# A change to a kernel

A Trainium2 kernel in raw Bass. Each change is traced through the code before it is run; then its result is given, and at the end why.

## The inputs

From the reference program:

~~~python
kernel_name = 'mk_vit_tower_postln_d1_tok_img1024_r4_b4d672'
~~~

The reference program's inputs, by name, type and shape:

~~~text
x: float32 [128, 3, 84, 84]
L0_tok_pixel_masks: float32 [4, 1, 168, 168]
L0_tok_conv_w: float32 [256, 3, 14, 14]
L0_tok_class_emb: float32 [256]
L0_tok_la_ln_q_g: float32 [256]
L0_tok_la_ln_q_b: float32 [256]
L0_tok_la_wq: float32 [256, 256]
L0_tok_la_ln_kv_g: float32 [256]
L0_tok_la_ln_kv_b: float32 [256]
L0_tok_la_wkv: float32 [256, 512]
L0_tok_la_proj_w: float32 [256, 256]
L0_tok_la_proj_b: float32 [256]
L0_tok_ga_ln_q_g: float32 [256]
L0_tok_ga_ln_q_b: float32 [256]
L0_tok_ga_wq: float32 [256, 256]
L0_tok_ga_ln_kv_g: float32 [256]
L0_tok_ga_ln_kv_b: float32 [256]
L0_tok_ga_wkv: float32 [256, 512]
L0_tok_ga_proj_w: float32 [256, 256]
L0_tok_ga_proj_b: float32 [256]
L0_tok_mod_w: float32 [256, 256]
L0_tok_mod_b: float32 [256]
L0_attn_Wq: float32 [256, 256]
L0_attn_bq: float32 [256]
L0_attn_Wk: float32 [256, 256]
L0_attn_bk: float32 [256]
L0_attn_Wv: float32 [256, 256]
L0_attn_bv: float32 [256]
L0_attn_rel_emb: float32 [16, 1023]
L0_ffn_W1: float32 [8, 256, 1024]
L0_ffn_b1: float32 [8, 1024]
L0_ffn_W2: float32 [8, 1024, 256]
L0_ffn_b2: float32 [8, 256]
L0_ffn_Wg: float32 [256, 8]
L0_ffn_bg: float32 [8]
~~~

## The kernel

This version passes the check below. Parts that the changes do not touch are left out, as marked.

~~~python
from contextlib import ExitStack
import concourse.bass as bass
from concourse import mybir
ALU = mybir.AluOpType
ACT = mybir.ActivationFunctionType
F32 = mybir.dt.float32
F32R = mybir.dt.float32r
U32 = mybir.dt.uint32
AX_X = mybir.AxisListType.X
EPS = 1e-5
def build(nc, x, conv_w, class_emb, q_g, q_b, wq, kv_g, kv_b, wkv, proj_w, proj_b, gq_g, gq_b, gwq,
          gkv_g, gkv_b, gwkv, gproj_w, gproj_b, mod_w, mod_b, aWq, abq, aWk, abk, aWv, abv, rel,
          W1, b1, W2, b2, Wg, bg, out):
    B, CIN, IMG, _ = x.shape
    C = conv_w.shape[0]
    PS = conv_w.shape[2]
    P = 128
    KC = C // P
    GRID = IMG // PS
    CS = 3
    NW = (GRID // CS) ** 2
    NP = CS * CS
    NT = NW * NP
    H8 = 8
    DH = C // H8
    T = NW + 1
    H16 = rel.shape[0]
    DK = C // H16
    E, _, HID = W1.shape
    J = HID // P
# ... lines 31 to 33 left out
    K = CL * PS
    NK = -(-LINES // CL)
    START = [min(k * CL, LINES - CL) for k in range(NK)]
    OVER = ((NK - 1) * CL - START[-1]) * PS
    CW = C + 2
# ... lines 39 to 46 stand in the diff
            return ctx.enter_context(nc.sbuf_tensor(name, shape, dt))
        def sem(name):
            return ctx.enter_context(nc.semaphore(name))
        psum = ctx.enter_context(nc.psum_tensor("psum", [P, 8, 512], F32))
        PATCH_BANK = (0, 1, 2)
# ... lines 52 to 57 stand in the diff
        ident = sb("ident", [P, P])
        minus_half = sb("minus_half", [P, 16])
        iota8i = sb("iota8i", [P, E], mybir.dt.int32)
        iota8 = sb("iota8", [P, E])
        wg_sb = sb("wg_sb", [P, KC, E])
# ... lines 63 to 72 left out
        rel_rows = sb("rel_rows", [P, H16, 2 * T - 1])
        conv_mean = sb("conv_mean", [P, 2, NK])
        sumsq = sb("sumsq", [P, NW, NP + 1])
        var_eps = sb("var_eps", [P, NW, NP + 1])
        rstd = sb("rstd", [P, NW, NP + 1])
# ... lines 78 to 80 left out
        bn = sb("bn", [P, T, 6])
        mv = sb("mv", [P, T, 2])
        ve = sb("ve", [P, T])
        rs = sb("rs", [P, T])
        gprob = sb("gprob", [P, NW, H8])
        gscore = sb("gscore", [P, 3, NW, H8])
        gstat = sb("gstat", [P, 3, H8])
# ... lines 88 to 93 stand in the diff
        lines = sbt("lines", [P, CS, LINES, IMG])
        patches = sbt("patches", [P, 3, LINES * PS])
# ... lines 96 to 127 left out
        def sbs(name, shape, dt=F32):
            return start_memory.enter_context(nc.sbuf_tensor(name, shape, dt))
# ... lines 130 to 137 left out
        prod = sbt("prod", [P, NP, C])
# ... lines 139 to 143 left out
        w1_hi, w1_lo, w2_hi, w2_lo = [], [], [], []
        for u in range(2):
# ... lines 146 to 155 stand in the diff
        xt_lo = sb("xt_lo", [P, KC, TOK], F32R)
        g8 = sb("g8", [P, 6, T, E])
        gt = sb("gt", [P, 10, T])
        top_at = sb("top_at", [P, T, E], U32)
        gates = sb("gates", [P, T, E])
        gates_t = sb("gates_t", [E, T, P])
        acc = sb("acc", [P, T, C])
# ... lines 163 to 197 left out
        turn_lo_done = sem("turn_lo_done")
        projected = sem("projected")
# ... lines 200 to 206 stand in the diff
        pool_weighed = sem("pool_weighed")
        shifted = sem("shifted")
        exp_done = sem("exp_done")
        probs_done = sem("probs_done")
        agg_done = sem("agg_done")
        local_done = sem("local_done")
        kvln_done = sem("kvln_done")
        class_ln_done = sem("class_ln_done")
# ... lines 215 to 222 stand in the diff
        xt_split = sem("xt_split")
        gate_scored = sem("gate_scored")
        gates_done = sem("gates_done")
        gates_turned = sem("gates_turned")
        gates_t_copied = sem("gates_t_copied")
        gate_bias_done = sem("gate_bias_done")
        gate_bias_used = sem("gate_bias_used")
# ... lines 230 to 236 left out
        acc_ready = sem("acc_ready")
# ... lines 238 to 240 left out
        RED, QUERY, SCORE, WEIGH, SUM, PROJ, LOCAL, MOD, GKV, TOKEN, GSCORE, QKV, QKVB = (
            10, 11, 13, 16, 18, 21, 23, 24, 25, 26, 27, 27, 29)
# ... lines 243 to 249 stand in the diff
                     (("query", QUERY), ("proj", PROJ), ("mod", MOD), ("gkv", GKV), ("qkv", QKV))
                     if s == NP * w + at]
            if s == CLASSQ:
                found.append(("gquery", 0))
            if s == CLASSO:
# ... lines 255 to 271 left out
        def copied(kind, w, part=0):
            return result_order.index((kind, w, part)) + 1
        def slot_of(t):
            w, n = divmod(t, NP)
            return n // CS, ((w % 2) * CS + n % CS) * PS
        VAR_ORDER = [found for s in range(STEPS) for found in
# ... lines 278 to 292 stand in the diff
        block = ctx.enter_context(nc.Block())
        @block.sync
        def _(sp):
# ... lines 296 to 299 left out
            def load(dst, src, which):
                sp.dma_start(dst, src).then_inc(which, 16)
# ... lines 302 to 340 left out
        def piece(j):
            if j < J // 2:
                k, h = divmod(j, J // 2 // KC)
                wide = HID * KC // (J // 2)
                cut = slice(h * wide, (h + 1) * wide)
# ... lines 346 to 349 left out
        def _(act):
# ... lines 351 to 379 left out
            def copy_result(kind, w, part):
                i = result_order.index((kind, w, part))
                act.wait_ge(projected, i + 1)
                src = psum[:, RESULT_BANK[i % 2], :]
# ... lines 384 to 404 left out
            for s in range(STEPS):
                if s < NT:
                    patch_highs(s)
                if s == 0:
                    act.wait_ge(kv_bias_made, 1)
                    nc.scalar.activation(kv_bias[:], psum[:, RESULT_BANK[1], :], ACT.Copy).then_inc(kv_bias_copied, 1)
# ... lines 411 to 422 left out
                for w in range(NW):
                    if s == NP * w + SCORE + 2:
                        act.wait_ge(shifted, w + 1)
                        nc.scalar.activation(score[:, 2], score[:, 1], ACT.Exp).then_inc(exp_done, 1)
                if SPLIT0 <= s < SPLIT0 + J:
# ... lines 428 to 430 left out
                    nc.scalar.activation(hi(0), raw, ACT.Copy).then_inc(w_hi_done, 1)
                if s == GATT:
                    act.wait_ge(shifted, NW + 1)
# ... lines 434 to 444 stand in the diff
            nc.scalar.activation(gt[:, 6], gt[:, 5], ACT.Exp).then_inc(exp_done, 1)
            def relu(e, j):
# ... lines 447 to 453 left out
            def split_high(e, u, j):
# ... lines 455 to 459 left out
                nc.scalar.activation(hi(u), raw, ACT.Copy).then_inc(w_hi_done, 1)
            def expert(e, u, more):
                for j in range(J):
                    relu(e, j)
                    if more:
                        split_high(e + 1, 1 - u, j)
# ... lines 466 to 471 left out
        def _(pe):
            pe.wait_ge(ident_made, 1)
            pe.wait_ge(first_loaded, 16)
            for k in range(NK):
                for h in range(KC):
                    last = nc.tensor.transpose(psum[0:K, k, h * P:(h + 1) * P],
# ... lines 478 to 482 left out
            def kv_bias_product():
                pe.wait_ge(kvb_widened, 1)
                pe.wait_ge(wkv_loaded, 16)
                for k in range(KC):
                    last = nc.tensor.matmul(psum[:, RESULT_BANK[1], :], kvb_wide[:, k, :], wkv_raw[:, k, :],
                                            start=(k == 0), stop=(k == KC - 1))
                last.then_inc(kv_bias_made, 1)
            def turn_patches(t):
                pe.wait_ge(patches_gathered, t + 1)
                for g, (a, b) in enumerate(GROUPS):
# ... lines 493 to 497 left out
                    for k in range(a, b):
                        last = nc.tensor.transpose(psum[0:K, bank, (k - a) * P:(k - a + 1) * P],
                                                   patches[:, t % 3, START[k] * PS:START[k] * PS + K], ident[:])
                    last.then_inc(patch_turned, 1)
            def convolve(t):
# ... lines 503 to 512 left out
                for m, (p, w) in enumerate(passes):
                    last = nc.tensor.matmul(dst, p, w, start=(m == 0), stop=(m == len(passes) - 1))
                last.then_inc(conv_done, 1)
            def turn(item):
# ... lines 517 to 522 left out
                if kind == "kv":
                    pe.wait_ge(cen_copied, w + 1)
                    src = cen[:, w % CEN_RING, 0:C]
                elif kind == "query":
                    pe.wait_ge(redln_done, w + 1)
                    src = redln[:]
                elif kind == "proj":
                    pe.wait_ge(agg_done, w + 1)
                    src = agg[:]
                elif kind == "mod":
                    pe.wait_ge(local_done, w + 1)
                    src = local[:, w % 2, :]
                elif kind == "gkv":
                    pe.wait_ge(kvln_done, w + 1)
                    src = kvln[:]
                elif kind == "gquery":
                    pe.wait_ge(class_ln_done, 1)
                    src = class_ln[:]
                elif kind == "gproj":
                    pe.wait_ge(gagg_done, 1)
                    src = gagg[:]
                else:
                    pe.wait_ge(token_done, w + 1)
                    src = hs[:, w, :]
                for k in range(KC):
                    last = nc.tensor.transpose(psum[:, TURN_BANK, k * P:(k + 1) * P],
                                               src[:, k * P:(k + 1) * P], ident[:])
                last.then_inc(turned, 1)
            def project(kind, w, part):
# ... lines 552 to 578 left out
                for m, (p, m_w) in enumerate(passes):
                    last = nc.tensor.matmul(psum[:, bank, 0:width], p, m_w, start=(m == 0),
                                            stop=(m == len(passes) - 1))
                last.then_inc(projected, 1)
            for s in range(STEPS):
# ... lines 584 to 593 left out
                if 0 <= s - KV_LAG < NT:
                    project("kv", s - KV_LAG, 0)
                for kind, w in extras(s - 1):
                    project(kind, w, 0)
                    if kind == "qkv":
# ... lines 599 to 610 stand in the diff
            for i in range(T):
                for k in range(KC):
                    last = nc.tensor.matmul(psum[:, GATE_BANK, i * E:(i + 1) * E],
# ... lines 614 to 620 stand in the diff
                b = HIDDEN_BANK[j % 2]
                cut = slice(j * P, (j + 1) * P)
                passes = [(w, xt) for k in range(KC) for w, xt in
                          ((w1_hi[u][:, k, cut], xt_hi[:, k, :]), (w1_hi[u][:, k, cut], xt_lo[:, k, :]),
                           (w1_lo[u][:, k, cut], xt_hi[:, k, :]))]
                for m, (w, xt) in enumerate(passes):
                    for a in range(2):
                        last = nc.tensor.matmul(psum[:, b + a, 0:HALF], w, xt[:, a * HALF:(a + 1) * HALF],
                                                start=(m == 0), stop=(m == len(passes) - 1))
                last.then_inc(hidden_done, 1)
            def outer(e, u, j):
# ... lines 632 to 634 left out
                for i in range(T):
                    if j == 0 and i % 2 == 0:
                        pe.wait_ge(acc_ready, BANKS * e + i // 2 + 1)
                    dst = psum[:, EXPERT_BANK + i // 2, (i % 2) * C:(i % 2 + 1) * C]
                    cut = slice(i * P, (i + 1) * P)
                    passes = ((h_hi[:, j % 2, cut], w2_hi[u][:, j, :]), (h_hi[:, j % 2, cut], w2_lo[u][:, j, :]),
                              (h_lo[:, j % 2, cut], w2_hi[u][:, j, :]))
                    for m, (h, w) in enumerate(passes):
                        last = nc.tensor.matmul(dst, h, w, start=(j == 0 and m == 0 and i % 2 == 0),
                                                stop=(j == J - 1 and m == 2), skip_group_check=True)
                last.then_inc(hidden_used, 1)
            def turn_gates(tiles):
                for i in tiles:
                    last = nc.tensor.transpose(psum[0:E, GATE_BANK, (i % 4) * P:(i % 4 + 1) * P], gates[:, i, :],
                                               ident[:])
                last.then_inc(gates_turned, 1)
            def second_bias(tiles):
                for i in tiles:
# ... lines 653 to 671 stand in the diff
                    outer(e, u, j - 1)
                    beside(j)
                if more:
                    pe.wait_ge(w_lo_done, J * e + J + J // 2)
                    hidden(e + 1, 1 - u, 0)
                outer(e, u, J - 1)
            pe.wait_ge(w_lo_done, J // 2)
            hidden(0, 0, 0)
            with pe.Fori(0, E // 2 - 1) as i:
# ... lines 681 to 687 stand in the diff
            def link(ins):
                chain[0] += 1
                ins.then_inc(pool_chain, 1)
                pool.wait_ge(pool_chain, chain[0])
            link(nc.gpsimd.memset(ident[:], 0.0))
# ... lines 693 to 695 left out
            nc.gpsimd.iota(iota8i[:], pattern=[[1, E]], base=0, channel_multiplier=0).then_inc(consts_made, 1)
            pool.wait_ge(consts_made, 1)
            nc.gpsimd.tensor_copy(iota8[:], iota8i[:]).then_inc(consts_made, 1)
            def power(dst, src, done):
                nc.gpsimd.tensor_tensor(dst, src, minus_half[:, 0:src.shape[1]], ALU.pow).then_inc(done, 1)
# ... lines 701 to 721 left out
            for k in range(KC):
                last = nc.gpsimd.tensor_copy(kvb_wide[:, k, :], kvb_cols[:, k:k + 1].broadcast_to([P, P]))
            last.then_inc(kvb_widened, 1)
            for s in range(STEPS):
                if s + 1 < NT:
                    gather_patches(s + 1)
                if 0 <= s - 1 < NT:
                    sum_reduced(s - 1)
                for w in range(NW):
# ... lines 731 to 738 stand in the diff
                                                     mu9[:, w:w + 1], ALU.mult, ALU.add))
                        if w == 0:
                            pool.wait_ge(late_loaded, 16 * LATE)
                        nc.gpsimd.tensor_tensor(redp[:, w % 2, :], redp[:, w % 2, :], row["proj_b"][:], ALU.add
                                                ).then_inc(redp_done, 1)
                    if at == SCORE:
                        pool.wait_ge(result_copied, copied("query", w))
# ... lines 746 to 751 stand in the diff
                    if at == WEIGH:
                        pool.wait_ge(probs_done, w + 1)
                        nc.gpsimd.tensor_tensor(
                            prod[:, 6:9, :].rearrange("p n (h d) -> p n h d", h=H8),
                            kv[:, w % 2, 6:9, C:2 * C].rearrange("p n (h d) -> p n h d", h=H8),
                            probe[:, 1, 6:9, :].unsqueeze(3).broadcast_to([P, 3, H8, DH]), ALU.mult
                        ).then_inc(pool_weighed, 1)
# ... lines 759 to 764 stand in the diff
                if SPLIT0 <= s < SPLIT0 + J:
                    j = s - SPLIT0
# ... lines 767 to 784 stand in the diff
            chain = [0]
            def link(ins):
                chain[0] += 1
                return ins.then_inc(dve_chain, 1)
            def settle():
                dve.wait_ge(dve_chain, chain[0])
# ... lines 791 to 803 left out
            for k in range(NK):
                dve.wait_ge(conv_hi_done, k + 1)
                V.scalar_tensor_tensor(out=conv_lo[0:K, k, 0:C], in0=psum[0:K, k, 0:C],
                                       scalar=conv_mean[0:K, 1, k:k + 1], in1=conv_hi[0:K, k, 0:C].bitcast(F32),
                                       op0=ALU.add, op1=ALU.subtract).then_inc(conv_w_centred, 1)
# ... lines 809 to 812 left out
            def split_wkv():
# ... lines 814 to 818 left out
                for k in range(KC):
                    last = V.scalar_tensor_tensor(out=wkv_lo[:, k, :], in0=wkv_raw[:, k, :], scalar=kvg_cols[:, k:k + 1],
# ... lines 821 to 841 left out
            def layer_norm_stats(src, i):
# ... lines 843 to 846 left out
                V.tensor_scalar(ve[:, i:i + 1], mv[:, i, 1:2], EPS, None, ALU.add).then_inc(var_done, 1)
            def layer_norm(dst, src, i, gain, bias, done):
# ... lines 849 to 852 left out
                V.tensor_tensor(dst, work[:], bias, ALU.add).then_inc(done, 1)
            def reduced_query(w):
                dve.wait_ge(rstd_done, VAR_ORDER.index(("red", w)) + 1)
# ... lines 856 to 859 left out
                V.tensor_tensor(redln[:], work[:], row["q_b"][:], ALU.add).then_inc(redln_done, 1)
            def heads(ap):
                return ap.rearrange("p n (h d) -> p n h d", h=H8)
            def score_products(w, c):
# ... lines 864 to 866 left out
                else:
                    link(V.tensor_tensor(prod[:, n, :], kv[:, w % 2, n, 0:C],
                                         q_sb[:, w % 2, :].unsqueeze(1).broadcast_to([P, 3, C]), ALU.mult))
                    settle()
# ... lines 871 to 877 stand in the diff
                link(V.tensor_tensor(score[:, 0], score[:, 0], qbk[:].unsqueeze(1).broadcast_to([P, NP, H8]), ALU.add))
                settle()
                link(V.tensor_reduce(stat8[:, 0, :], score[:, 0].rearrange("p n h -> p h n"), AX_X, ALU.max))
                settle()
                V.tensor_tensor(score[:, 1], score[:, 0], stat8[:, 0, :].unsqueeze(1).broadcast_to([P, NP, H8]),
                                ALU.subtract).then_inc(shifted, 1)
            def softmax_weights(w):
                dve.wait_ge(exp_done, w + 1)
# ... lines 886 to 892 left out
                V.tensor_tensor(probe[:, 1], probe[:, 0], rstd[:, w, 0:NP].unsqueeze(2).broadcast_to([P, NP, H8]),
                                ALU.mult).then_inc(probs_done, 1)
            def weigh_values(w, c):
                n = slice(3 * c, 3 * c + 3)
                dve.wait_ge(probs_done, w + 1)
                link(V.tensor_tensor(heads(prod[:, n, :]), heads(kv[:, w % 2, n, C:2 * C]),
                                     probe[:, 1, n, :].unsqueeze(3).broadcast_to([P, 3, H8, DH]), ALU.mult))
            def sum_values(w, part):
                cut = slice(part * C // 2, (part + 1) * C // 2)
# ... lines 902 to 904 left out
                if part == 1:
                    settle()
                    V.tensor_tensor(agg[:], agg[:], kv_bias[:, C:2 * C], ALU.add).then_inc(agg_done, 1)
            def take_qkv(w):
                dve.wait_ge(result_copied, copied("qkv", w, 1))
# ... lines 910 to 915 stand in the diff
                if s == 0:
                    split_wkv()
                if 0 <= s - KV_LAG < NT:
                    turn_low(s - KV_LAG)
                if 0 <= s - 1 < NT:
# ... lines 921 to 924 left out
                if s == CLASSQ:
                    dve.wait_ge(rstd_done, VAR_ORDER.index(("class", 0)) + 1)
                    layer_norm(class_ln[:], row["class"][:], NW, row["gq_g"][:], row["gq_b"][:], class_ln_done)
                for w in range(NW):
                    at = s - NP * w
                    if at == RED:
                        dve.wait_ge(sumsq_done, NP * (w + 1))
                        dve.wait_ge(red_summed, NP * (w + 1))
# ... lines 933 to 936 left out
                        V.tensor_scalar(var_eps[:, w, NP:NP + 1], sumsq[:, w, NP:NP + 1], 1.0 / (C * NP * NP), EPS,
                                        ALU.mult, ALU.add).then_inc(var_done, 1)
# ... lines 939 to 982 left out
                if s == GATT:
# ... lines 984 to 986 left out
                    V.tensor_tensor(gscore[:, 1], gscore[:, 0], gstat[:, 0, :].unsqueeze(1).broadcast_to([P, NW, H8]),
                                    ALU.subtract).then_inc(shifted, 1)
                    dve.wait_ge(exp_done, NW + 1)
# ... lines 990 to 993 left out
                    V.tensor_tensor(gprob[:], gscore[:, 2], gstat[:, 2, :].unsqueeze(1).broadcast_to([P, NW, H8]),
                                    ALU.mult).then_inc(probs_done, 1)
                    dve.wait_ge(probs_done, NW + 1)
# ... lines 997 to 999 left out
                    V.tensor_reduce(gagg[:], prod[:, 0:NW, :].rearrange("p n c -> p c n"), AX_X, ALU.add
                                    ).then_inc(gagg_done, 1)
                if s == CLASSO + 2:
                    dve.wait_ge(result_copied, copied("gproj", 0))
                    link(V.tensor_tensor(work[:], res[:, 2, :], row["gproj_b"][:], ALU.add))
                    settle()
# ... lines 1006 to 1057 stand in the diff
                settle()
                for i in range(T):
                    link(V.bn_aggr(mv[:, i, :], bn[:, i, :]))
                settle()
                V.tensor_scalar(ve[:], mv[:, :, 1], EPS, None, ALU.add).then_inc(var_done, 1)
                dve.wait_ge(rstd_done, VAR_ORDER.index(which) + 1)
# ... lines 1064 to 1078 stand in the diff
                                 row["bg"][:].unsqueeze(1).broadcast_to(per_token), ALU.add))
            settle()
            link(V.tensor_reduce(gt[:, 0], g8[:, 0], AX_X, ALU.max))
            settle()
            V.tensor_tensor(g8[:, 1], g8[:, 0], gt[:, 0].unsqueeze(2).broadcast_to(per_token), ALU.subtract
                            ).then_inc(shifted, 1)
            dve.wait_ge(exp_done, NW + 3)
# ... lines 1086 to 1096 left out
            V.tensor_tensor(gt[:, 5], g8[:, 4, :, 1], g8[:, 4, :, 0], ALU.subtract).then_inc(shifted, 1)
            settle()
            link(V.tensor_copy(gt[:, 3:5], top_at[:, :, 0:2].rearrange("p t k -> p k t")))
            dve.wait_ge(exp_done, NW + 4)
# ... lines 1101 to 1112 left out
            V.tensor_tensor(gates[:], g8[:, 0], g8[:, 5], ALU.add).then_inc(gates_done, 1)
# ... lines 1114 to 1122 left out
            def split_low(e, u, j):
                raw, hi, lo = piece(j)
                dve.wait_ge(w_hi_done, J * e + j + 1)
                V.tensor_tensor(lo(u), raw, hi(u).bitcast(F32), ALU.subtract).then_inc(w_lo_done, 1)
            def add_expert(e):
                dve.wait_ge(hidden_used, J * e + J)
                dve.wait_ge(acc_ready, BANKS * e + BANKS)
                for i in range(T):
                    last = V.scalar_tensor_tensor(out=acc[:, i, :],
                                                  in0=psum[:, EXPERT_BANK + i // 2, (i % 2) * C:(i % 2 + 1) * C],
                                                  scalar=gates[:, i, bass.ds(e, 1)], in1=acc[:, i, :],
# ... lines 1134 to 1154 stand in the diff
                for j in range(1, J):
                    split_hidden(e, j)
                    if more:
                        split_low(e + 1, 1 - u, j)
# ... lines 1159 to 1172 stand in the diff
    "x", "L0_tok_conv_w", "L0_tok_class_emb", "L0_tok_la_ln_q_g", "L0_tok_la_ln_q_b", "L0_tok_la_wq",
    "L0_tok_la_ln_kv_g", "L0_tok_la_ln_kv_b", "L0_tok_la_wkv", "L0_tok_la_proj_w", "L0_tok_la_proj_b",
# ... lines 1175 to 1196 left out
~~~

## The check

Each version is built for the chip and then run in the instruction-level simulator with its race detector on. The run must end, and the outputs must be finite and agree with the reference within bounds. A version can fail by a data race, a semaphore race, a deadlock, NaN or inf, wrong values, a read of memory that it has not written, or a refusal by the build. The simulator fills memory that was never written with NaN and refuses most reads of bytes that still belong to an earlier tile.

## Change 1, to the kernel above

~~~diff
--- before.py
+++ after.py
@@ -39,8 +39,13 @@
     GROUPS = [(0, 3), (3, NK)]
     TOK = T * P
     HALF = TOK // 2
-    KV_LAG = 4
+    KV_LAG = 2
     CEN_RING = KV_LAG + 1
+    POOL_QUERIES = (1, 0)
+    DVE_QUERIES = (2, 3, 4)
+    PE_SUMS = (2, 1, 0)
+    DVE_SUMS = (3, 4)
+    XT_ORDER = (1, 2, 3, 4, 0)
     BANKS = -(-T // 2)
     with ExitStack() as ctx:
         def sb(name, shape, dt=F32):
@@ -52,6 +57,7 @@
         CONV_BANK = (3, 4)
         TURN_BANK = 5
         RESULT_BANK = (6, 7)
+        XT_BANK = (4, 5, 6)
         HIDDEN_BANK = (0, 2)
         EXPERT_BANK = 4
         GATE_BANK = 7
@@ -88,6 +94,7 @@
         hs = sb("hs", [P, T, C])
         aq = sb("aq", [P, T, C])
         akv = sb("akv", [P, T, 2 * C])
+        att_raw = sb("att_raw", [P, T, H16, T])
         tokenizer_memory = ExitStack()
         def sbt(name, shape, dt=F32):
             return tokenizer_memory.enter_context(nc.sbuf_tensor(name, shape, dt))
@@ -146,10 +153,10 @@
             for parts, name, shape in ((w1_hi, "w1_hi", [P, KC, HID]), (w1_lo, "w1_lo", [P, KC, HID]),
                                        (w2_hi, "w2_hi", [P, J, C]), (w2_lo, "w2_lo", [P, J, C])):
                 parts.append(sb(f"{name}{u}", shape, F32R))
-        att_prod = sb("att_prod", [P, 2, T, C])
+        att_prod = sb("att_prod", [P, T, T, C])
         att_s = sb("att_s", [P, 3, T, H16, T])
         att_m = sb("att_m", [P, 3, T, H16])
-        att_o = sb("att_o", [P, T, C])
+        att_o = sb("att_o", [P, len(DVE_SUMS), C])
         h1 = sb("h1", [P, T, C])
         xt_f = sb("xt_f", [P, KC, TOK])
         xt_hi = sb("xt_hi", [P, KC, TOK], F32R)
@@ -200,7 +207,6 @@
         result_copied = sem("result_copied")
         var_done = sem("var_done")
         rstd_done = sem("rstd_done")
-        patch_rstd_done = sem("patch_rstd_done")
         redln_done = sem("redln_done")
         redp_done = sem("redp_done")
         pool_scored = sem("pool_scored")
@@ -215,8 +221,11 @@
         gagg_done = sem("gagg_done")
         token_done = sem("token_done")
         qkv_done = sem("qkv_done")
-        pool_prod_done = sem("pool_prod_done")
-        pool_prod_used = sem("pool_prod_used")
+        pool_paired = sem("pool_paired")
+        pairs_scored = sem("pairs_scored")
+        pool_valued = sem("pool_valued")
+        dve_valued = sem("dve_valued")
+        values_summed = sem("values_summed")
         h1_done = sem("h1_done")
         xt_copied = sem("xt_copied")
         xt_turned = sem("xt_turned")
@@ -243,7 +252,7 @@
         CLASSQ = 6
         GATT = NP * (NW - 1) + GSCORE + 1
         CLASSO = GATT + 2
-        SPLIT0 = 50
+        SPLIT0 = NT + 2
         STEPS = CLASSO + 6
         def extras(s):
             found = [(kind, w) for w in range(NW) for kind, at in
@@ -278,15 +287,19 @@
                      [("class", 0)] * (s == CLASSQ - 1)
                      + [("red", w) for w in range(NW) if s == NP * w + RED]
                      + [("local", w) for w in range(NW) if s == NP * w + LOCAL]]
-        VAR_ORDER += ["attention", "output"]
+        VAR_ORDER += ["attention", "attention_last", "output"]
         LATE = 26
-        POOL_ROWS = 2
-        DVE_ORDER = [2, 0, 3, 4, 1]
-        def attention_product(eng, half, i, b):
-            if half == 0:
-                return eng.tensor_tensor(att_prod[:, b], akv[:, :, 0:C],
-                                         aq[:, i, :].unsqueeze(1).broadcast_to([P, T, C]), ALU.mult)
-            return eng.tensor_tensor(att_prod[:, b].rearrange("p j (h d) -> p j h d", h=H16),
+        POOL_PAIRS = 3
+        def pairs_step(w):
+            return NP * w + QKVB + 1 if w < NW else CLASSO + 5
+        def pair_products(eng, w, own, a, b):
+            if own:
+                return eng.tensor_tensor(prod[:, 0:w + 1, :], akv[:, T - 1 - w:T, 0:C],
+                                         aq[:, w, :].unsqueeze(1).broadcast_to([P, w + 1, C]), ALU.mult)
+            return eng.tensor_tensor(prod[:, w + 1 + a:w + 1 + b, :], aq[:, a:b, :],
+                                     akv[:, T - 1 - w, 0:C].unsqueeze(1).broadcast_to([P, b - a, C]), ALU.mult)
+        def weigh_tokens(eng, i):
+            return eng.tensor_tensor(att_prod[:, i].rearrange("p j (h d) -> p j h d", h=H16),
                                      akv[:, :, C:2 * C].rearrange("p j (h d) -> p j h d", h=H16),
                                      att_s[:, 1, i].rearrange("p h j -> p j h").unsqueeze(3).broadcast_to(
                                          [P, T, H16, DK]), ALU.mult)
@@ -434,11 +447,11 @@
                     nc.scalar.activation(gscore[:, 2], gscore[:, 1], ACT.Exp).then_inc(exp_done, 1)
             act.wait_ge(shifted, NW + 2)
             nc.scalar.activation(att_s[:, 2], att_s[:, 1], ACT.Exp).then_inc(exp_done, 1)
-            for i in range(T):
-                act.wait_ge(xt_turned, i + 1)
-                nc.scalar.activation(xt_f[:, :, i * P:(i + 1) * P],
-                                     psum[:, RESULT_BANK[i % 2], 0:C].rearrange("p (k t) -> p k t", k=KC),
-                                     ACT.Copy).then_inc(xt_copied, 1)
+            for n, i in enumerate(XT_ORDER):
+                act.wait_ge(xt_turned, n + 1)
+                src = psum[:, XT_BANK[n % 3], 0:C].rearrange("p (k t) -> p k t", k=KC)
+                nc.scalar.activation(xt_hi[:, :, i * P:(i + 1) * P], src, ACT.Copy)
+                nc.scalar.activation(xt_f[:, :, i * P:(i + 1) * P], src, ACT.Copy).then_inc(xt_copied, 1)
             act.wait_ge(shifted, NW + 3)
             nc.scalar.activation(g8[:, 2], g8[:, 1], ACT.Exp).then_inc(exp_done, 1)
             act.wait_ge(shifted, NW + 4)
@@ -599,12 +612,24 @@
                         project(kind, w, 1)
                 for item in extras(s):
                     turn(item)
-            for i in range(T):
-                pe.wait_ge(h1_done, i + 1)
-                if i >= 2:
-                    pe.wait_ge(xt_copied, i - 1)
+            for n, i in enumerate(PE_SUMS):
+                if i in POOL_QUERIES:
+                    pe.wait_ge(pool_valued, POOL_QUERIES.index(i) + 1)
+                else:
+                    pe.wait_ge(dve_valued, DVE_QUERIES.index(i) + 1)
+                pe.wait_ge(token_done, T)
+                nc.tensor.matmul(psum[:, n, 0:C], ident[:], hs[:, i, :], start=True, stop=False)
+                for j in range(T):
+                    last = nc.tensor.matmul(psum[:, n, 0:C], ident[:], att_prod[:, i, j, :], start=False,
+                                            stop=(j == T - 1))
+                last.then_inc(values_summed, 1)
+            for n, i in enumerate(XT_ORDER):
+                pe.wait_ge(h1_done, n + 1)
+                if n >= 3:
+                    pe.wait_ge(xt_copied, n - 2)
+                    pe.wait_ge(xt_split, n - 2)
                 for k in range(KC):
-                    last = nc.tensor.transpose(psum[:, RESULT_BANK[i % 2], k * P:(k + 1) * P],
+                    last = nc.tensor.transpose(psum[:, XT_BANK[n % 3], k * P:(k + 1) * P],
                                                h1[:, i, k * P:(k + 1) * P], ident[:])
                 last.then_inc(xt_turned, 1)
             pe.wait_ge(xt_copied, T)
@@ -614,7 +639,7 @@
                                             xt_f[:, k, i * P:(i + 1) * P], wg_sb[:, k, :],
                                             start=(k == 0), stop=(k == KC - 1))
             last.then_inc(gate_scored, 1)
-            pe.wait_ge(xt_split, 2)
+            pe.wait_ge(xt_split, T)
             def hidden(e, u, j):
                 if j >= 2:
                     pe.wait_ge(relu_done, J * e + j - 1)
@@ -653,19 +678,22 @@
                     last = nc.tensor.matmul(psum[:, GATE_BANK, (i % 2) * C:(i % 2 + 1) * C], gates_t[:, i, :],
                                             b2_sb[:], start=True, stop=True, skip_group_check=True)
                 last.then_inc(gate_bias_done, 1)
-            def beside(j):
-                if j == 1:
+            def beside(n):
+                if n == 1:
                     pe.wait_ge(gates_done, 1)
                     turn_gates(range(0, 4))
-                if j == 3:
+                if n == 3:
                     pe.wait_ge(gates_t_copied, 1)
                     turn_gates(range(4, T))
-                if j in (5, 6, 7):
-                    if j == 5:
-                        pe.wait_ge(gates_t_copied, 2)
-                    else:
-                        pe.wait_ge(gate_bias_used, j - 5)
-                    second_bias(range(2 * (j - 5), min(2 * (j - 5) + 2, T)))
+                if n == 5:
+                    pe.wait_ge(gates_t_copied, 2)
+                    second_bias(range(0, 2))
+                if n == 7:
+                    pe.wait_ge(gate_bias_used, 1)
+                    second_bias(range(2, 4))
+                if n == J + 3:
+                    pe.wait_ge(gate_bias_used, 2)
+                    second_bias(range(4, T))
             def expert(e, u, more=True, beside=lambda j: None):
                 for j in range(1, J):
                     hidden(e, u, j)
@@ -681,7 +709,7 @@
                 expert(2 * i, 0)
                 expert(2 * i + 1, 1)
             expert(E - 2, 0, beside=beside)
-            expert(E - 1, 1, more=False)
+            expert(E - 1, 1, more=False, beside=lambda j: beside(J + j))
         @block.gpsimd
         def _(pool):
             chain = [0]
@@ -731,8 +759,7 @@
                     at = s - NP * w
                     if at == RED:
                         pool.wait_ge(var_done, VAR_ORDER.index(("red", w)) + 1)
-                        power(rstd[:, w, NP:NP + 1], var_eps[:, w, NP:NP + 1], rstd_done)
-                        power(rstd[:, w, 0:NP], var_eps[:, w, 0:NP], patch_rstd_done)
+                        power(rstd[:, w, :], var_eps[:, w, :], rstd_done)
                         link(nc.gpsimd.tensor_scalar(mu9[:, w:w + 1], redsum[:, w % 2, C:C + 1], 1.0 / NP, None,
                                                      ALU.mult))
                         link(nc.gpsimd.tensor_scalar(redp[:, w % 2, :], redsum[:, w % 2, 0:C], 1.0 / NP,
@@ -746,6 +773,8 @@
                         pool.wait_ge(result_copied, copied("kv", NP * w + NP - 1))
                         if w >= 1:
                             pool.wait_ge(agg_done, w)
+                        if w >= 2:
+                            pool.wait_ge(pairs_scored, w - 1)
                         nc.gpsimd.tensor_tensor(prod[:, 6:9, :], kv[:, w % 2, 6:9, 0:C],
                                                 q_sb[:, w % 2, :].unsqueeze(1).broadcast_to([P, 3, C]), ALU.mult
                                                 ).then_inc(pool_scored, 1)
@@ -759,6 +788,14 @@
                     if at == LOCAL:
                         pool.wait_ge(var_done, VAR_ORDER.index(("local", w)) + 1)
                         power(rs[:, w:w + 1], ve[:, w:w + 1], rstd_done)
+                for w in range(1, T):
+                    if s == pairs_step(w):
+                        pool.wait_ge(qkv_done, w + 1)
+                        pool.wait_ge(pairs_scored, w)
+                        pool.wait_ge(agg_done, min(w + 2, NW))
+                        if w + 2 > NW:
+                            pool.wait_ge(gagg_done, 1)
+                        pair_products(nc.gpsimd, w, False, max(0, w - POOL_PAIRS), w).then_inc(pool_paired, 1)
                 if s == CLASSQ - 1:
                     pool.wait_ge(var_done, VAR_ORDER.index(("class", 0)) + 1)
                     power(rs[:, NW:T], ve[:, NW:T], rstd_done)
@@ -767,18 +804,18 @@
                     raw, hi, lo = piece(j)
                     pool.wait_ge(w_hi_done, j + 1)
                     nc.gpsimd.tensor_tensor(lo(0), raw, hi(0).bitcast(F32), ALU.subtract).then_inc(w_lo_done, 1)
-            for half in (0, 1):
-                if half == 1:
-                    pool.wait_ge(probs_done, NW + 2)
-                for i in range(POOL_ROWS):
-                    if half == 0:
-                        pool.wait_ge(qkv_done, T)
-                    if i or half:
-                        pool.wait_ge(pool_prod_used, POOL_ROWS * half + i)
-                    attention_product(nc.gpsimd, half, i, 1).then_inc(pool_prod_done, 1)
-            pool.wait_ge(var_done, len(VAR_ORDER) - 1)
-            power(rs[:], ve[:], rstd_done)
-            pool.wait_ge(var_done, len(VAR_ORDER))
+            pool.wait_ge(probs_done, NW + 2)
+            for i in POOL_QUERIES:
+                weigh_tokens(nc.gpsimd, i).then_inc(pool_valued, 1)
+            pool.wait_ge(var_done, VAR_ORDER.index("attention") + 1)
+            power(rs[:, 1:T], ve[:, 1:T], rstd_done)
+            pool.wait_ge(var_done, VAR_ORDER.index("attention_last") + 1)
+            power(rs[:, 0:1], ve[:, 0:1], rstd_done)
+            pool.wait_ge(h1_done, T)
+            for b in range(BANKS):
+                cut = slice(2 * b, min(2 * b + 2, T))
+                nc.gpsimd.tensor_copy(acc[:, cut, :], h1[:, cut, :]).then_inc(acc_ready, 1)
+            pool.wait_ge(var_done, VAR_ORDER.index("output") + 1)
             power(rs[:], ve[:], rstd_done)
         @block.vector
         def _(dve):
@@ -871,7 +908,6 @@
                 link(V.tensor_reduce(score[:, 0, n, :], heads(prod[:, n, :]), AX_X, ALU.add))
             def softmax_shift(w):
                 by_patch = rstd[:, w, 0:NP].unsqueeze(2).broadcast_to([P, NP, H8])
-                dve.wait_ge(patch_rstd_done, w + 1)
                 settle()
                 link(V.tensor_tensor(score[:, 0], score[:, 0], by_patch, ALU.mult))
                 settle()
@@ -910,6 +946,22 @@
                 V.tensor_tensor(aq[:, w, :], qkv_res[:, 0:C], row["qkv_b"][:, 0:C], ALU.add)
                 V.tensor_tensor(akv[:, T - 1 - w, :], qkv_res[:, C:3 * C], row["qkv_b"][:, C:3 * C], ALU.add
                                 ).then_inc(qkv_done, 1)
+            def score_pairs(w):
+                dve.wait_ge(qkv_done, w + 1)
+                first = max(0, w - POOL_PAIRS)
+                settle()
+                link(pair_products(V, w, True, 0, w + 1))
+                if first:
+                    link(pair_products(V, w, False, 0, first))
+                settle()
+                by_head = prod.rearrange("p n (h d) -> p n h d", h=H16)
+                ins = V.tensor_reduce(att_raw[:, w, :, T - 1 - w:T].rearrange("p h j -> p j h"),
+                                      by_head[:, 0:w + 1], AX_X, ALU.add)
+                if w:
+                    link(ins)
+                    dve.wait_ge(pool_paired, w)
+                    ins = V.tensor_reduce(att_raw[:, 0:w, :, T - 1 - w], by_head[:, w + 1:2 * w + 1], AX_X, ALU.add)
+                ins.then_inc(pairs_scored, 1)
             for s in range(STEPS):
                 if s < NT:
                     patch_lows(s)
@@ -1006,52 +1058,63 @@
                     V.tensor_tensor(hs[:, NW, :], work[:], row["class"][:], ALU.add).then_inc(token_done, 1)
                 if s == CLASSO + 5:
                     take_qkv(NW)
-            for n in range(2 * T):
-                half, i = divmod(n, T)
-                if n == 0:
-                    dve.wait_ge(qkv_done, T)
-                if n == T:
-                    settle()
-                    dve.wait_ge(pool_prod_used, POOL_ROWS)
-                    for k in range(T):
-                        link(V.scalar_tensor_tensor(out=att_s[:, 0, k], in0=att_s[:, 0, k], scalar=DK ** -0.5,
-                                                    in1=rel_rows[:, :, k:k + T], op0=ALU.mult, op1=ALU.add))
-                    settle()
-                    link(V.tensor_reduce(att_m[:, 0], att_s[:, 0], AX_X, ALU.max))
-                    settle()
-                    over_keys = [P, T, H16, T]
-                    V.tensor_tensor(att_s[:, 1], att_s[:, 0], att_m[:, 0].unsqueeze(3).broadcast_to(over_keys),
-                                    ALU.subtract).then_inc(shifted, 1)
-                    dve.wait_ge(exp_done, NW + 2)
-                    link(V.tensor_reduce(att_m[:, 1], att_s[:, 2], AX_X, ALU.add))
-                    settle()
-                    link(V.reciprocal(att_m[:, 2], att_m[:, 1]))
-                    settle()
-                    V.tensor_tensor(att_s[:, 1], att_s[:, 2], att_m[:, 2].unsqueeze(3).broadcast_to(over_keys),
-                                    ALU.mult).then_inc(probs_done, 1)
-                    dve.wait_ge(probs_done, NW + 2)
-                row_i = DVE_ORDER[i]
-                if row_i < POOL_ROWS:
-                    dve.wait_ge(pool_prod_done, POOL_ROWS * half + row_i + 1)
-                    b = 1
-                else:
-                    settle()
-                    link(attention_product(V, half, row_i, 0))
-                    settle()
-                    b = 0
-                if half == 0:
-                    ins = V.tensor_reduce(att_s[:, 0, row_i].rearrange("p h j -> p j h"),
-                                          att_prod[:, b].rearrange("p j (h d) -> p j h d", h=H16), AX_X, ALU.add)
-                else:
-                    ins = V.tensor_reduce(att_o[:, row_i, :], att_prod[:, b].rearrange("p j c -> p c j"), AX_X, ALU.add)
-                if b == 1:
-                    ins.then_inc(pool_prod_used, 1)
-                else:
-                    link(ins)
-            settle()
-            dve.wait_ge(pool_prod_used, 2 * POOL_ROWS)
-            link(V.tensor_tensor(att_o[:], att_o[:], hs[:], ALU.add))
-            settle()
+                for w in range(T):
+                    if s == pairs_step(w):
+                        score_pairs(w)
+            settle()
+            dve.wait_ge(pairs_scored, T)
+            over_keys = [P, T, H16, T]
+            for k in range(T):
+                link(V.scalar_tensor_tensor(out=att_s[:, 0, k], in0=att_raw[:, k], scalar=DK ** -0.5,
+                                            in1=rel_rows[:, :, k:k + T], op0=ALU.mult, op1=ALU.add))
+            settle()
+            link(V.tensor_reduce(att_m[:, 0], att_s[:, 0], AX_X, ALU.max))
+            settle()
+            V.tensor_tensor(att_s[:, 1], att_s[:, 0], att_m[:, 0].unsqueeze(3).broadcast_to(over_keys),
+                            ALU.subtract).then_inc(shifted, 1)
+            dve.wait_ge(exp_done, NW + 2)
+            link(V.tensor_reduce(att_m[:, 1], att_s[:, 2], AX_X, ALU.add))
+            settle()
+            link(V.reciprocal(att_m[:, 2], att_m[:, 1]))
+            settle()
+            V.tensor_tensor(att_s[:, 1], att_s[:, 2], att_m[:, 2].unsqueeze(3).broadcast_to(over_keys),
+                            ALU.mult).then_inc(probs_done, 1)
+            dve.wait_ge(probs_done, NW + 2)
+            for i in DVE_QUERIES:
+                weigh_tokens(V, i).then_inc(dve_valued, 1)
+            for n, i in enumerate(DVE_SUMS):
+                dve.wait_ge(dve_valued, DVE_QUERIES.index(i) + 1)
+                link(V.tensor_reduce(att_o[:, n, :], att_prod[:, i].rearrange("p j c -> p c j"), AX_X, ALU.add))
+            settle()
+            dve.wait_ge(token_done, T)
+            link(V.tensor_tensor(att_o[:], att_o[:], hs[:, DVE_SUMS[0]:DVE_SUMS[-1] + 1, :], ALU.add))
+            settle()
+            def attended(i):
+                return psum[:, PE_SUMS.index(i), 0:C] if i in PE_SUMS else att_o[:, DVE_SUMS.index(i), :]
+            def stats(i):
+                if i in PE_SUMS:
+                    dve.wait_ge(values_summed, PE_SUMS.index(i) + 1)
+                link(V.bn_stats(bn[:, i, :], attended(i)))
+                settle()
+                link(V.bn_aggr(mv[:, i, :], bn[:, i, :]))
+            for i in DVE_SUMS + PE_SUMS[:-1]:
+                stats(i)
+            settle()
+            V.tensor_scalar(ve[:, 1:T], mv[:, 1:T, 1], EPS, None, ALU.add).then_inc(var_done, 1)
+            stats(0)
+            settle()
+            V.tensor_scalar(ve[:, 0:1], mv[:, 0:1, 1], EPS, None, ALU.add).then_inc(var_done, 1)
+            dve.wait_ge(rstd_done, VAR_ORDER.index("attention") + 1)
+            for n, i in enumerate(XT_ORDER):
+                if i == 0:
+                    dve.wait_ge(rstd_done, VAR_ORDER.index("attention_last") + 1)
+                V.tensor_scalar(h1[:, i, :], attended(i), mv[:, i, 0:1], rs[:, i:i + 1], ALU.subtract, ALU.mult
+                                ).then_inc(h1_done, 1)
+            for n, i in enumerate(XT_ORDER):
+                dve.wait_ge(xt_copied, n + 1)
+                V.tensor_tensor(xt_lo[:, :, i * P:(i + 1) * P],
+                                psum[:, XT_BANK[n % 3], 0:C].rearrange("p (k t) -> p k t", k=KC),
+                                xt_hi[:, :, i * P:(i + 1) * P].bitcast(F32), ALU.subtract).then_inc(xt_split, 1)
             def normalise(src, dst, which, done):
                 for i in range(T):
                     link(V.bn_stats(bn[:, i, :], src[:, i, :]))
@@ -1064,15 +1127,6 @@
                 for i in range(T):
                     V.tensor_scalar(dst[:, i, :], src[:, i, :], mv[:, i, 0:1], rs[:, i:i + 1], ALU.subtract, ALU.mult
                                     ).then_inc(done, 1)
-            normalise(att_o, h1, "attention", h1_done)
-            dve.wait_ge(h1_done, T)
-            for b in range(BANKS):
-                cut = slice(2 * b, min(2 * b + 2, T))
-                V.tensor_copy(acc[:, cut, :], h1[:, cut, :]).then_inc(acc_ready, 1)
-            dve.wait_ge(xt_copied, T)
-            V.tensor_copy(xt_hi[:], xt_f[:]).then_inc(xt_split, 1)
-            dve.wait_ge(xt_split, 1)
-            V.tensor_tensor(xt_lo[:], xt_f[:], xt_hi[:].bitcast(F32), ALU.subtract).then_inc(xt_split, 1)
             dve.wait_ge(gate_scored, 1)
             per_token = [P, T, E]
             link(V.tensor_tensor(g8[:, 0], psum[:, GATE_BANK, 0:T * E].rearrange("p (t e) -> p t e", e=E),
@@ -1134,21 +1188,21 @@
                                                   op0=ALU.mult, op1=ALU.add)
                     if i % 2 == 1 or i == T - 1:
                         last.then_inc(acc_ready, 1)
-            def beside(j):
-                if j in (2, 4):
-                    dve.wait_ge(gates_turned, j // 2)
-                    a, b = (0, 4) if j == 2 else (4, T)
+            def beside(n):
+                if n in (2, 4):
+                    dve.wait_ge(gates_turned, n // 2)
+                    a, b = (0, 4) if n == 2 else (4, T)
                     V.tensor_copy(gates_t[:, a:b, :], psum[0:E, GATE_BANK, 0:(b - a) * P].rearrange(
                         "e (i t) -> e i t", t=P)).then_inc(gates_t_copied, 1)
-                if j in (6, 7, 8):
-                    n = j - 6
-                    a, b = 2 * n, min(2 * n + 2, T)
-                    dve.wait_ge(gate_bias_done, n + 1)
-                    dve.wait_ge(acc_ready, BANKS * (E - 2) + BANKS)
+                if n in (6, J + 1, J + 5):
+                    r = (6, J + 1, J + 5).index(n)
+                    a, b = 2 * r, min(2 * r + 2, T)
+                    dve.wait_ge(gate_bias_done, r + 1)
+                    dve.wait_ge(acc_ready, BANKS * (E - 2 + n // J) + BANKS)
                     V.tensor_tensor(acc[:, a:b, :], psum[:, GATE_BANK, 0:(b - a) * C].rearrange("p (i c) -> p i c", c=C),
                                     acc[:, a:b, :], ALU.add).then_inc(gate_bias_used, 1)
-                    if j == J:
-                        dve.wait_ge(gate_bias_used, BANKS)
+                if n in (7, J + 7):
+                    dve.wait_ge(gate_bias_used, 1 if n == 7 else BANKS)
             def expert(e, u, more=True, beside=lambda j: None):
                 if more:
                     split_low(e + 1, 1 - u, 0)
@@ -1159,14 +1213,13 @@
                     beside(j)
                 if more:
                     split_hidden(e + 1, 0)
-                beside(J)
                 add_expert(e)
             split_hidden(0, 0, first=True)
             with dve.Fori(0, E // 2 - 1) as i:
                 expert(2 * i, 0)
                 expert(2 * i + 1, 1)
             expert(E - 2, 0, beside=beside)
-            expert(E - 1, 1, more=False)
+            expert(E - 1, 1, more=False, beside=lambda j: beside(J + j))
             dve.wait_ge(acc_ready, BANKS * E + BANKS)
             normalise(acc, fin, "output", fin_done)
 _INS = [
~~~

### Trace

1. The hunks in order, without judgement.
 - Constants: KV_LAG 4→2, so CEN_RING 5→3; new query, sum and transpose orders.
 - XT_BANK (4, 5, 6).
 - New `att_raw`; `att_prod` becomes [P, T, T, C]; `att_o` shrinks to two rows.
 - `patch_rstd_done`, `pool_prod_done`, `pool_prod_used` go; five semaphores arrive.
 - SPLIT0 50→NT+2; VAR_ORDER gains "attention_last".
 - `pair_products` works in `prod`, `weigh_tokens` in `att_prod`.
 - ACT copies each transposed tile into `xt_hi` and `xt_f`.
 - PE sums weighted values in banks 0-2 and transposes through banks 4-6.
 - `beside` is spread over the last two experts on PE and DVE.
 - Pool: one power per window, pair products, value products, split powers, `acc` copies.
 - DVE: `score_pairs` in the loop, new softmax front, `stats`, `h1`, `xt_lo`.

2. Numbers. `gates_t`, the slot arithmetic and BANKS fit T=5, NW=4, NT=36, NP=9. GATT=27+27+1=55, CLASSO=57, STEPS=63. `pairs_step` gives 30, 39, 48, 57, 62. C=256 and J=8 fit the bank slices and the old `j in (6, 7, 8)` with `j == J`.

3. KV_LAG. `project("kv", s - KV_LAG, 0)` now runs t=0 at step 2 and t=35 at step 37. Does kv(w+2) overwrite kv(w) too early? Its first copy moves from step 9w+22 to 9w+20; SUM=18 puts the two halves of `sum_values` near 9w+18 and 9w+19. The step order admits it; the wait in `copy_result` and the PE lines placing the kv turn are left out. No printed line contradicts the lag.

4. SPLIT0=38. The last patch is handled at step 35 and the last kv at 37. Does ACT's `hi(0)` at step 38 overwrite live tokenizer memory? The four u=0 parts take 8 KiB each. ACT has waited for the last patches to be turned, and `turn_patches` waits `patches_gathered, t + 1`, so the gathers from `lines` are finished. The exact overlap and the raw-weight load waits are left out. Pool's `w_hi_done, j + 1` still pairs with the same ACT step.

5. Pair coverage. `akv` holds token t at T-1-t. Own products for w use `akv[T-1-w:T]` and land in `att_raw[:, w, :, T-1-w:T]`. The others use queries 0..w-1 against token w and land at column T-1-w. For w=0 that is one cell; for w=2, three own and two others; for w=4, five and four. All 25 cells are written once, in the stored key order that `rel_rows[:, :, k:k + T]` matched before.

6. Slots in `prod` (nine). Pool writes [2:3], [3:5], [4:7], [6:9] for w=1..4; at w=4 DVE writes [0:5] and [5:6]. There is no overlap and the end is exactly 9. `dve.wait_ge(pool_paired, w)` meets Pool's increments numbered from w=1.

7. Does pair work collide with window work in `prod`? Step 9w+30 is phase 21 of window w+1 and phase 12 of window w+2, between SUM and SCORE=13. Pool waits `agg_done, min(w + 2, NW)`: 3 at step 39, 4 at 48, and at 57 also `gagg_done`, because GATT used `prod[:, 0:NW]` at 55. In the other direction, Pool's SCORE write for w=2 (step 31) waits `pairs_scored, 1`, and w=3 (step 40) waits 2. DVE's own writes follow its reads behind DVE's own waits: `qkv_done` and `settle()` in `score_pairs`, and a `settle()` on a later DVE instruction ahead of `score_products`. Closed both ways.

8. Is there a cycle? At step 39 Pool needs `qkv_done` 2, from DVE step 38, and `pairs_scored` 1, from step 30. DVE then needs `pool_paired` 1. At step 62 `take_qkv(NW)` precedes `score_pairs(4)` on DVE. No cycle.

9. Merged power. `power(rstd[:, w, :], ...)` reads ten columns of `minus_half`, which has 16. `softmax_shift` lost its wait, but `reduced_query(w)` already waited `rstd_done` for ("red", w), and the one instruction now writes both parts. Closed.

10. Same-engine reads after writes on DVE. The VectorE page warns that DRAIN does not protect them. `score_pairs` waits `qkv_done` before reading `aq`/`akv` and settles before reducing. The unlinked last reduce is covered by `pairs_scored, T`. The value products wait `probs_done`; the sums wait `dve_valued` 2 and 3 for queries 3 and 4; `att_o` and `mv` are settled before use.

11. PE sums. n=0 is query 2 (`dve_valued` 1), n=1 is query 1 (`pool_valued` 1), n=2 is query 0 (`pool_valued` 2). Each takes its own bank, with start=True on `hs` and five matmuls without start, so no group clears another's bits. `attended` maps 2, 1, 0 to banks 0, 1, 2, and `stats` waits 1, 2, 3. DVE reads a finished bank while PE writes a different one. The identity product returns the fp32 operand apart from fp32 rounding.

12. Does `att_prod` reuse `prod` bytes that are still live? Pool starts after `probs_done, NW + 2`, and DVE reaches that only after `pairs_scored, T`. All `prod` use is then over.

13. Variance counts. "attention" and "attention_last" each have one `var_done` and one `rstd_done`. Rows 1:5 need queries 3, 4, 2, 1, exactly the first `stats` loop; row 0 follows. `h1` in order 1, 2, 3, 4, 0 waits for the last power only at i=0. "output" follows with its own increment.

14. Transposes. n=0..2 use banks 4-6; n=3 waits `xt_copied` 1 and `xt_split` 1, n=4 waits 2. ACT's second copy carries `xt_copied`, so DVE reads a bank after both ACT reads of it. The PSUM page counts two readers in one bank and quadrant as a collision, and this wait keeps them apart. DVE emits all five `h1` before the first split, so PE's n=3 wait does not starve it.
 Banks 4-6 were used by convolutions, turns and results; the last qkv copy and DVE's use of it precede `h1_done`. Experts overwrite 0-6 after `xt_split, T`.

15. `acc`. Pool adds three to `acc_ready` after `h1_done, T`. `add_expert(0)` waits 3 before DVE increments, so the two producers do not mix.

16. `beside`. PE posts bias at n=5, 7, 11; DVE consumes at 6, 9, 13. PE n=7 waits DVE's n=6, and n=11 waits n=9, both earlier trips. DVE's `acc_ready` is 3(E-2)+3 at n=6 and 3(E-1)+3 at n=9 and 13, counts reached by the preceding `add_expert`. The waits at n=7 and 15 precede the `acc` additions. The removed `beside(J)` held only the third add and its wait, both moved.

17. Space and build. The late phase grows by 15,360 + 1,600 − 3,072 = 13,888 bytes per partition; the total cannot be formed because allocations are left out. `prod.rearrange` is called on the tensor rather than on a slice; the printed lines do not settle that form. Each operation has a legal engine: Pool touches only SBUF, and the `xt_lo` subtraction has one PSUM input.

18. No fault follows from the printed lines. The riskiest access is Pool's pair product into `prod` at step 57; `pool.wait_ge(gagg_done, 1)` with `pairs_scored, w` closes it. What remains is the unseen kv and cen ring waits under the shorter lag, the earlier split, and the space total. The forecast is a pass.

Verdict before the run: it passes the check (chance of passing: 77 in 100).

### Result

The version passed the check.

## Why change 1 passed

A near version failed with a data race:

~~~text
PsumBankConflict: PSUM bank conflict (core 0): PE WRITE(psum) and the earlier DVE READ(psum) both use PSUM bank 7, partitions 0-31, and nothing orders them: the earlier instruction is DVE instruction #421 and engine PE is only synchronized with DVE instructions through #420.
Prior Instruction I-4840 : DVE TensorTensor wait:S[xt_copied]>=4 out=[dt.float32r@xt_lo_set+512:[[1280, 128], [640, 2], [1, 128]]] in=[dt.float32@psum_set+3584:[[4096, 128], [1, 256]], dt.float32@xt_hi_set+512:[[1280, 128], [640, 2], [1, 128]]] op=AluOpType.subtract  update:S[xt_split]++1
[cut]
~~~

From that version to this one:

~~~diff
--- before.py
+++ after.py
@@ -58,4 +58,5 @@
         TURN_BANK = 5
         RESULT_BANK = (6, 7)
+        XT_BANK = (4, 5, 6)
         HIDDEN_BANK = (0, 2)
         EXPERT_BANK = 4
@@ -449,5 +450,5 @@
             for n, i in enumerate(XT_ORDER):
                 act.wait_ge(xt_turned, n + 1)
-                src = psum[:, RESULT_BANK[n % 2], 0:C].rearrange("p (k t) -> p k t", k=KC)
+                src = psum[:, XT_BANK[n % 3], 0:C].rearrange("p (k t) -> p k t", k=KC)
                 nc.scalar.activation(xt_hi[:, :, i * P:(i + 1) * P], src, ACT.Copy)
                 nc.scalar.activation(xt_f[:, :, i * P:(i + 1) * P], src, ACT.Copy).then_inc(xt_copied, 1)
@@ -625,9 +626,9 @@
             for n, i in enumerate(XT_ORDER):
                 pe.wait_ge(h1_done, n + 1)
-                if n >= 2:
-                    pe.wait_ge(xt_copied, n - 1)
-                    pe.wait_ge(xt_split, n - 1)
+                if n >= 3:
+                    pe.wait_ge(xt_copied, n - 2)
+                    pe.wait_ge(xt_split, n - 2)
                 for k in range(KC):
-                    last = nc.tensor.transpose(psum[:, RESULT_BANK[n % 2], k * P:(k + 1) * P],
+                    last = nc.tensor.transpose(psum[:, XT_BANK[n % 3], k * P:(k + 1) * P],
                                                h1[:, i, k * P:(k + 1) * P], ident[:])
                 last.then_inc(xt_turned, 1)
@@ -1113,5 +1114,5 @@
                 dve.wait_ge(xt_copied, n + 1)
                 V.tensor_tensor(xt_lo[:, :, i * P:(i + 1) * P],
-                                psum[:, RESULT_BANK[n % 2], 0:C].rearrange("p (k t) -> p k t", k=KC),
+                                psum[:, XT_BANK[n % 3], 0:C].rearrange("p (k t) -> p k t", k=KC),
                                 xt_hi[:, :, i * P:(i + 1) * P].bitcast(F32), ALU.subtract).then_inc(xt_split, 1)
             def normalise(src, dst, which, done):
~~~

The easiest place to break is the stretch between the transposes and the gate product. PE starts the gate product after `pe.wait_ge(xt_copied, T)`. `pe.wait_ge(xt_split, T)` comes only after that product, so DVE may still be reading transposed tiles from PSUM. `XT_BANK = (4, 5, 6)` keeps those reads out of `GATE_BANK = 7`. PE's last split wait there is `xt_split, n - 2` at n=4, which is 2, so the reads that may still be open at that point are n=2 in bank 6, n=3 in bank 4 and n=4 in bank 5. The experts write those banks only after `xt_split` reaches T.

The near version used `RESULT_BANK[n % 2]`, which puts n=3 in bank 7. Its message names that read: `wait:S[xt_copied]>=4`, psum offset 3584 = 7*512. PE's last split wait there was `xt_split, n - 1` at n=4, which is 3. That matches "only synchronized with DVE instructions through #420", with the n=3 split as #421. The PE write is not identified in the message; it is likely the gate product, the next PE write to bank 7.

The deciding rule is in the message and on the PSUM page: two engines in one bank and quadrant must be ordered, whichever bytes they touch.

On a chip. No chip run of this version is shown, and a pass in the simulator leaves that open.

The trace in hindsight. The forecast was right. Step 14 came nearest: it checked the reuse waits in banks 4-6 and the experts' wait on `xt_split, T`. It never set the gate product in bank 7, which runs before that wait, against DVE's open reads, so the tightest place went unexamined. Step 18 named the `prod` access at step 57 as the riskiest instead.

Steps 3, 4 and 17 rested on left-out lines. The pass settles, for the check, their doubts about the ring waits under the shorter lag, the overlap with the earlier split, the space total and the `prod.rearrange` form.

To carry over. When a PSUM read moves to another engine or gains a second reader, list every access to that bank by another engine, reads included, and check that a wait orders it with the new read, by the earlier engine's own semaphore or through an engine that waited for it, or that the banks or quadrants differ. Include the write that comes just before the catch-all wait.
